# A change to a kernel

A Trainium2 kernel in Tile for eight cores. Each change is traced through the code before it is run; then its result is given, and at the end why.

## The inputs

From the reference program:

~~~python
kernel_name = 'mk_decoder_postln_d1_seqx_r8_07e46f'
~~~

The reference program's inputs, by name, type and shape, before any split over the cores:

~~~text
x: bfloat16 [4, 256, 256]
ctx_1024: bfloat16 [4, 256, 128]
L0_attn_w_qkv: bfloat16 [6144, 256]
L0_attn_w_o: bfloat16 [256, 2048]
L0_xattn_Wq: bfloat16 [128, 128]
L0_xattn_bq: bfloat16 [128]
L0_xattn_Wk: bfloat16 [128, 128]
L0_xattn_bk: bfloat16 [128]
L0_ffn_weight: bfloat16 [256, 256]
L0_ffn_gate_w: bfloat16 [8, 256]
L0_ffn_A_w: bfloat16 [8, 16, 256]
L0_ffn_B_w: bfloat16 [8, 256, 16]
~~~

## The kernel

This version passes the check below. Lines that stand in the diff are not repeated here, as marked.

~~~python
import functools
import numpy as np
import ml_dtypes
import concourse.bass as bass
from concourse import mybir
from concourse.masks import make_identity
from concourse.libnrt import (
    PhysicalAddress,
    get_dma_mask_from_physical,
    logical_to_physical_core_id,
    TRN2_NUM_CORES_PER_NODE,
)
from concourse.kernels.custom_comms.operand import DstId, remote_transfer
BF = mybir.dt.bfloat16
F = mybir.dt.float32
AF = mybir.ActivationFunctionType
ALU = mybir.AluOpType
AX = mybir.AxisListType
NODE = TRN2_NUM_CORES_PER_NODE
EPS = 1e-5
NEG = -1e30
HEADS = 4
CHIP = [list(range(8))]
@functools.cache
def phys_of(node_id):
    return [logical_to_physical_core_id(lg, node_id, trn_type="TRN2") for lg in range(NODE)]
def pick(mask, n, taken=0):
    free = [e for e in range(16) if (mask & ~taken) >> e & 1][:n]
    assert len(free) == n, (hex(mask), hex(taken), n)
    return sum(1 << e for e in free)
def input_shard_spec():
    return {
        "x": ("core_a", None, None),
        "ctx_1024": (("core_a", "core_b"), None, None),
        "L0_attn_w_o": (None, ("core_b", "hbm")),
    }
# ... lines 37 to 51 stand in the diff
    w = ins["L0_attn_w_qkv"]
    x = ins["x"][:, :, :].flatten_outer_dims()
# ... lines 54 to 65 stand in the diff
    ):
        def tp(name="tp"):
# ... lines 68 to 353 stand in the diff
            f2 = mm("f2")
            for t in range(2):
# ... lines 356 to 388 stand in the diff
                gs[:, 1:2],
                gw[:].rearrange("p (e o) -> p e o", o=1).broadcast_to([128, 8, 16]),
                ALU.mult,
                ALU.mult,
# ... lines 393 to 411 stand in the diff
                me = lg % 8
                pd = tab[lg - me]
                pa = PhysicalAddress.from_phys(pd)
                m = pick(get_dma_mask_from_physical(psrc, pd), n_fin)
# ... lines 416 to 426 stand in the diff
                if me == 0:
                    cc.wait_inc(s2, 8 * n_fin, acquire=[every[:]])
        SP.dma_start(out[0:512].rearrange("(r p) d -> p r d", p=128), every[:, 0:4])
        ACT.dma_start(out[512:1024].rearrange("(r p) d -> p r d", p=128), every[:, 4:8])
~~~

## The check

Each version is built for the chip and then run in the instruction-level simulator with its race detector on. The run must end, and the outputs must be finite and agree with the reference within bounds. A version can fail by a data race, a semaphore race, a deadlock, NaN or inf, wrong values, a read of memory that it has not written, or a refusal by the build. The simulator fills memory that was never written with NaN and refuses most reads of bytes that still belong to an earlier tile. Tile gives a tile its slot at its first write; tiles of one tag take their slots in the order in which the code first writes them, while other ready work may be reordered; a deadlock over slots is found when the kernel is built.

## Change 1, to the kernel above

~~~diff
--- before.py
+++ after.py
@@ -37,15 +37,14 @@
 def rope_tables():
     inv = (1.0 / 10000.0 ** (np.arange(0, 128, 2, dtype=np.float32) / 128)).astype(np.float32)
     ang = np.arange(256, dtype=np.float32)[None, :] * np.concatenate([inv, inv])[:, None]
-    sgn = np.where(np.arange(128) < 64, -1.0, 1.0).astype(np.float32)[:, None]
-    return np.cos(ang), np.sin(ang) * sgn
+    return np.concatenate([np.cos(ang), np.sin(ang)], axis=1).astype(ml_dtypes.bfloat16)
 def mask_tables():
     i = np.arange(128)[:, None]
     c = np.arange(128)[None, :]
     ok0 = (c <= i) & (c > i - 64)
     ok1 = ok0 | ((i < 64) & (c > 64 + i))
     z = np.float32(0.0)
-    return np.where(ok0, z, np.float32(NEG)), np.where(ok1, z, np.float32(NEG))
+    return np.concatenate([np.where(o, z, np.float32(NEG)) for o in (ok0, ok1)], axis=1).astype(ml_dtypes.bfloat16)
 def kernel(tc, ins, outs):
     nc = tc.nc
     PE, ACT, DVE, POOL, SP = nc.tensor, nc.scalar, nc.vector, nc.gpsimd, nc.sync
@@ -54,12 +53,6 @@
     wo = ins["L0_attn_w_o"][:, :]
     ctx = ins["ctx_1024"][:, :, :].flatten_outer_dims()
     out = outs[0][:, :, :].flatten_outer_dims()
-    cos, sin = rope_tables()
-    m0, m1 = mask_tables()
-    rope_np = np.concatenate([cos, sin], axis=1).astype(ml_dtypes.bfloat16)
-    mask_np = np.concatenate([m0, m1, m0, m1], axis=1).astype(ml_dtypes.bfloat16)
-    eye = np.eye(256, dtype=np.float32).reshape(2, 128, 256).transpose(1, 0, 2)
-    cen_np = np.stack([eye - 1.0 / 256, eye - 2.0 / 256], axis=1).reshape(128, 1024).astype(ml_dtypes.bfloat16)
     with (
         tc.tile_pool(name="sb", bufs=1) as sb,
         tc.tile_pool(name="ps", bufs=1, space=bass.MemoryType.PSUM) as ps,
@@ -68,286 +61,321 @@
             return ps.tile([128, 1024], BF, name=name, tag="tp", bufs=2)
         def mm(name="mm"):
             return ps.tile([128, 512], F, name=name, tag="mm", bufs=6)
-        ACT.preload_act_table_set("natural_log_exp_and_others")
-        idn = sb.tile([128, 128], BF, name="idn")
+        def S(name, shape, dt=BF):
+            return sb.tile(shape, dt, name=name)
+        def warm(n):
+            acc = mm("warm")
+            for _ in range(n):
+                PE.matmul(acc[:], hot[:, 0:128], hot[:], start=True, stop=True)
+        hot = S("hot", [128, 512])
+        DVE.memset(hot[:], 0.0)
+        idn = S("idn", [128, 128])
         make_identity(nc, idn[:])
-        every = sb.tile([128, 8, 256], BF, name="every")
-        POOL.memset(every[:], 0.0)
-        xn = sb.tile([128, 4, 256], BF, name="xn")
+        xn = S("xn", [128, 4, 256])
         SP.dma_start(xn[:], x.rearrange("(t p) d -> p t d", p=128))
         pid = SP.partition_id()
         j = pid % 4
-        wn = sb.tile([128, 12, 256], BF, name="wn")
+        wn = S("wn", [128, 12, 256])
         for i in range(3):
             SP.dma_start(
                 wn[:, 4 * i : 4 * i + 4, :],
                 w[bass.ds(j * 512 + 2048 * i, 512), :].rearrange("(t p) d -> p t d", p=128),
             )
-        xo = sb.tile([128, 256], BF, name="xo")
+        xo = S("xo", [128, 256])
         SP.dma_start(xo[:], x[bass.ds(j * 128, 128), :])
-        ctxn = sb.tile([128, 2, 128], BF, name="ctxn")
+        won = S("won", [128, 2, 512])
+        SP.dma_start(won[:], wo.rearrange("(t p) i -> p t i", p=128))
+        ctxn = S("ctxn", [128, 2, 128])
         ACT.dma_start(ctxn[:], ctx.rearrange("(t p) d -> p t d", p=128))
-        wqk = sb.tile([128, 2, 128], BF, name="wqk")
+        wqk = S("wqk", [128, 2, 128])
         ACT.dma_start(wqk[:, 0, :], ins["L0_xattn_Wq"][:, :])
         ACT.dma_start(wqk[:, 1, :], ins["L0_xattn_Wk"][:, :])
-        bqk = sb.tile([128, 2], BF, name="bqk")
+        bqk = S("bqk", [128, 2])
         ACT.dma_start(bqk[:, 0:1], ins["L0_xattn_bq"][:].rearrange("(p o) -> p o", o=1))
         ACT.dma_start(bqk[:, 1:2], ins["L0_xattn_bk"][:].rearrange("(p o) -> p o", o=1))
-        rope = sb.tile([128, 2, 256], BF, name="rope")
-        POOL.dma_start(rope[:], nc.inline_tensor(rope_np, name="rope_tab")[:, :].rearrange("p (a n) -> p a n", a=2))
-        mask = sb.tile([128, 512], BF, name="mask")
-        POOL.dma_start(mask[:], nc.inline_tensor(mask_np, name="mask_tab")[:, :])
-        cen = sb.tile([128, 2, 2, 256], BF, name="cen")
-        POOL.dma_start(cen[:], nc.inline_tensor(cen_np, name="cen_tab")[:, :].rearrange("p (a t n) -> p a t n", a=2, t=2))
-        won = sb.tile([128, 2, 512], BF, name="won")
-        POOL.dma_start(won[:], wo.rearrange("(t p) i -> p t i", p=128))
-        fwn = sb.tile([128, 2, 256], BF, name="fwn")
+        ACT.preload_act_table_set("natural_log_exp_and_others")
+        rope = S("rope", [128, 2, 256])
+        POOL.dma_start(rope[:], nc.inline_tensor(rope_tables(), name="rope_tab")[:, :].rearrange("p (a n) -> p a n", a=2))
+        fwn = S("fwn", [128, 2, 256])
         POOL.dma_start(fwn[:], ins["L0_ffn_weight"][:, :].rearrange("(t p) h -> p t h", p=128))
-        an = sb.tile([128, 256], BF, name="an")
+        mask = S("mask", [128, 256])
+        POOL.dma_start(mask[:], nc.inline_tensor(mask_tables(), name="mask_tab")[:, :])
+        an = S("an", [128, 256])
         POOL.dma_start(an[:], ins["L0_ffn_A_w"][:, :, :].flatten_outer_dims())
-        gn = sb.tile([8, 256], BF, name="gn")
+        gn = S("gn", [8, 256])
         POOL.dma_start(gn[:], ins["L0_ffn_gate_w"][:, :])
-        bn = sb.tile([128, 2, 8, 16], BF, name="bn")
+        bn = S("bn", [128, 2, 8, 16])
         for t in range(2):
             POOL.dma_start(bn[:, t], ins["L0_ffn_B_w"][:, t * 128 : t * 128 + 128, :].rearrange("e p r -> p e r"))
+        every = S("every", [128, 8, 256])
+        cen = S("cen", [128, 2, 2, 256])
         C = cen[:, 0]
         IC = cen[:, 1]
-        xT = sb.tile([128, 2, 512], BF, name="xT")
+        DVE.memset(cen[:, 0], -1.0 / 256)
+        DVE.memset(cen[:, 1], -2.0 / 256)
+        for a in range(2):
+            for t in range(2):
+                DVE.tensor_scalar(cen[:, a, t, t * 128 : t * 128 + 128], idn[:], -(a + 1.0) / 256, None, ALU.add)
+        xT = S("xT", [128, 2, 512])
+        wT = S("wT", [128, 3, 2, 512])
+        qk = S("qk", [128, 2, 2, 2, 512])
+        tt1 = S("tt1", [128, 2, 2, 2, 1024])
+        qr = S("qr", [128, 2, 2, 2, 512])
+        v = S("v", [128, 4, 512])
+        vm = S("vm", [128, 2, 512])
+        woT = S("woT", [128, HEADS, 256])
+        yp = S("yp", [128, 4, 2, 128])
+        zr = S("zr", [128, 4, 2, 128])
+        fin = S("fin", [128, 256])
+        oT = S("oT", [128, HEADS, 512])
+        nmax = S("nmax", [128, 4, 4], F)
+        ssum = S("ssum", [128, 4, 4], F)
+        srec = S("srec", [128, 4, 4], F)
+        pe_ = S("pexp", [128, 4, 4, 128])
+        pn = S("pnrm", [128, 4, 4, 128])
+        pT = S("pT", [128, 4, 4, 128])
+        def transpose_w(i):
+            pt = tp()
+            for k in range(2):
+                for t in range(4):
+                    if i == 2:
+                        dst = pt[:, (k * 4 + t) * 128 : (k * 4 + t) * 128 + 128]
+                    else:
+                        g = (k * 2 + t // 2) * 256
+                        dst = pt[:, g : g + 256].rearrange("p (a h f) -> p h a f", h=2, a=2)[:, t % 2]
+                    PE.transpose(dst, wn[:, 4 * i + t, k * 128 : k * 128 + 128], idn[:])
+            DVE.tensor_copy(wT[:, i].rearrange("p k n -> p (k n)"), pt[:])
+        def project(i, hp):
+            for a in range(2):
+                acc = mm()
+                for k in range(2):
+                    o = hp * 256 + a * 128
+                    PE.matmul(acc[:], wT[:, i, k, o : o + 128], xT[:, k, :], start=k == 0, stop=k == 1)
+                ACT.activation(qk[:, i, hp, a, :], acc[:], AF.Copy, scale=(128.0**-0.5 if i == 0 else 1.0))
+        def rotate(i, hp):
+            src = qk[:, i, hp].rearrange("p a (b n) -> p (a b) n", b=2)
+            dst = tt1[:, i, hp].rearrange("p s (g n) -> p s g n", n=256)
+            for s in range(2):
+                DVE.tensor_tensor(dst[:, s], src, rope[:, s : s + 1, :].broadcast_to([128, 4, 256]), ALU.mult)
+            t = tt1[:, i, hp].rearrange("p s (a n) -> p s a n", a=2)
+            POOL.tensor_tensor(qr[:, i, hp, 0], t[:, 0, 0], t[:, 1, 1], ALU.subtract)
+            DVE.tensor_tensor(qr[:, i, hp, 1], t[:, 0, 1], t[:, 1, 0], ALU.add)
+        def project_v():
+            for t in range(4):
+                acc = mm()
+                for k in range(2):
+                    PE.matmul(acc[:], xT[:, k, t * 128 : t * 128 + 128], wT[:, 2, k, :], start=k == 0, stop=k == 1)
+                ACT.copy(v[:, t, :], acc[:])
+            vv = v[:].rearrange("p (b t) n -> p b t n", t=2)
+            SP.dma_start(vm[0:64], vv[0:64, :, 1, :])
+            SP.dma_start(vm[64:128], vv[64:128, :, 0, :])
+        def transpose_wo():
+            pt = tp()
+            for h in range(HEADS):
+                for t in range(2):
+                    PE.transpose(pt[:, h * 256 + t * 128 : h * 256 + t * 128 + 128], won[:, t, h * 128 : h * 128 + 128], idn[:])
+            DVE.tensor_copy(woT[:].rearrange("p h n -> p (h n)"), pt[:])
+        ctxT = S("ctxT", [128, 512])
+        bqkf = S("bqkf", [128, 2], F)
+        cq = S("cq", [128, 2, 256])
+        cmax = S("cmax", [128, 2], F)
+        csum = S("csum", [128, 2], F)
+        crec = S("crec", [128, 2], F)
+        cexp = S("cexp", [128, 2, 256])
+        catt = S("catt", [128, 2, 256])
+        mT = S("mT", [128, 2, 256])
+        ffn = S("ffn", [128, 2, 392])
+        lb = S("lb", [128, 256])
+        bigU = S("bigU", [128, 2, 512])
+        bigF = S("bigF", [128, 2, 392])
+        def ctx_transpose():
+            pt = tp()
+            for t in range(2):
+                PE.transpose(pt[:, t * 128 : t * 128 + 128], ctxn[:, t, :], idn[:])
+                PE.transpose(pt[:, 256 + t * 128 : 256 + t * 128 + 128], wqk[:, t, :], idn[:])
+            DVE.tensor_copy(ctxT[:], pt[:, 0:512])
+            DVE.tensor_copy(bqkf[:], bqk[:])
+        def ctx_project():
+            acc = mm()
+            for t in range(2):
+                PE.matmul(acc[:, t * 256 : t * 256 + 256], ctxT[:, 256 + t * 128 : 384 + t * 128], ctxT[:, 0:256], start=True, stop=True)
+                ACT.activation(cq[:, t, :], acc[:, t * 256 : t * 256 + 256], AF.Identity, bias=bqkf[:, t : t + 1])
+        def ctx_softmax():
+            acc = mm()
+            for t in range(2):
+                PE.matmul(acc[:, t * 256 : t * 256 + 256], cq[:, 0, t * 128 : t * 128 + 128], cq[:, 1, :], start=True, stop=True)
+            DVE.tensor_reduce(cmax[:], acc[:].rearrange("p (t n) -> p t n", t=2), AX.X, ALU.max, negate=True)
+            for t in range(2):
+                ACT.activation(cexp[:, t, :], acc[:, t * 256 : t * 256 + 256], AF.Exp, bias=cmax[:, t : t + 1], accum_out=csum[:, t : t + 1])
+            DVE.reciprocal(crec[:], csum[:])
+            for t in range(2):
+                DVE.scalar_tensor_tensor(catt[:, t, :], cexp[:, t, :], crec[:, t : t + 1], IC[:, t, :], ALU.mult, ALU.add)
+        def ctx_map():
+            acc = mm()
+            for o in range(2):
+                for t in range(2):
+                    PE.matmul(acc[:, o * 256 : o * 256 + 256], C[:, t, o * 128 : o * 128 + 128], catt[:, t, :], start=t == 0, stop=t == 1)
+            ACT.copy(mT[:].rearrange("p t n -> p (t n)"), acc[:])
+        def ffn_mats():
+            acc = mm()
+            for o in range(2):
+                dst = acc[:, o * 256 : o * 256 + 256]
+                for t in range(2):
+                    PE.matmul(dst, fwn[:, t, o * 128 : o * 128 + 128], C[:, t, :], start=t == 0, stop=False)
+                PE.matmul(dst, idn[:], C[:, o, :], start=False, stop=True)
+            ACT.copy(ffn[:, :, 0:256], acc[:].rearrange("p (t n) -> p t n", t=2))
+            pt = tp()
+            for o in range(2):
+                PE.transpose(pt[:, o * 136 : o * 136 + 128], an[:, o * 128 : o * 128 + 128], idn[:])
+                PE.transpose(pt[:, o * 136 + 128 : o * 136 + 136], gn[:, o * 128 : o * 128 + 128], idn[0:8, 0:8])
+            DVE.tensor_copy(ffn[:, :, 256:392], pt[:, 0:272].rearrange("p (t n) -> p t n", t=2))
+        def lora_mats():
+            acc = mm()
+            for t in range(2):
+                PE.matmul(acc[:, 0:256], bn[:, t].rearrange("p e r -> p (e r)"), C[:, t, :], start=t == 0, stop=t == 1)
+            ACT.activation(lb[:], acc[:, 0:256], AF.Copy, scale=16.0)
+        def big_mats():
+            acc = mm()
+            for o in range(2):
+                for t in range(2):
+                    PE.matmul(acc[:, o * 256 : o * 256 + 256], mT[:, t, o * 128 : o * 128 + 128], C[:, t, :], start=t == 0, stop=t == 1)
+            ACT.copy(bigU[:, :, 0:256], acc[:].rearrange("p (t n) -> p t n", t=2))
+            for o in range(2):
+                acc = mm()
+                for t in range(2):
+                    PE.matmul(acc[:, 0:392], mT[:, t, o * 128 : o * 128 + 128], ffn[:, t, :], start=t == 0, stop=t == 1)
+                if o == 0:
+                    DVE.tensor_copy(bigF[:, o, :], acc[:, 0:392])
+                else:
+                    ACT.copy(bigF[:, o, :], acc[:, 0:392])
+        def scores(u):
+            hp, b = divmod(u, 2)
+            acc = mm("S")
+            PE.matmul(acc[:], idn[:], mask[:].rearrange("p (o n) -> p o n", o=1).broadcast_to([128, 2, 256]), start=True, stop=False, skip_group_check=True)
+            g = dict(start=False, stop=True, skip_group_check=True)
+            for o, qa, qn, ka, kn, c in ((0, 0, 128, 0, 128, 0), (0, 128, 128, 128, 64, 128), (0, 128, 64, 64, 64, 192), (64, 192, 64, 192, 64, 192)):
+                for a in range(2):
+                    for hl in range(2):
+                        P = slice(hl * 64, hl * 64 + 64)
+                        q = qr[P, 0, hp, a, b * 256 + qa : b * 256 + qa + qn]
+                        kk = qr[P, 1, hp, a, b * 256 + ka : b * 256 + ka + kn]
+                        PE.matmul(acc[o : o + qn, hl * 256 + c : hl * 256 + c + kn], q, kk, **g)
+            return acc
+        def softmax(u, acc):
+            DVE.tensor_reduce(nmax[:, u], acc[:].rearrange("p (t n) -> p t n", t=4), AX.X, ALU.max, negate=True)
+            for t in range(4):
+                ACT.activation(
+                    pe_[:, u, t, :], acc[:, t * 128 : t * 128 + 128], AF.Exp, bias=nmax[:, u, t : t + 1], accum_out=ssum[:, u, t : t + 1]
+                )
+        def normalize(u):
+            DVE.reciprocal(srec[:, u], ssum[:, u])
+            for t in range(4):
+                DVE.tensor_scalar(pn[:, u, t, :], pe_[:, u, t, :], srec[:, u, t : t + 1], None, ALU.mult)
+            pt = tp("pT")
+            for t in range(4):
+                PE.transpose(pt[:, t * 128 : t * 128 + 128], pn[:, u, t, :], idn[:])
+            DVE.tensor_copy(pT[:, u].rearrange("p t n -> p (t n)"), pt[:, 0:512])
+        def apply_v(u):
+            hp, b = divmod(u, 2)
+            acc = mm("O")
+            for hl in range(2):
+                h = 2 * hp + hl
+                hs = slice(h * 128, h * 128 + 128)
+                o0 = hl * 256
+                pa, pb = pT[:, u, 2 * hl, :], pT[:, u, 2 * hl + 1, :]
+                va, vb = v[:, 2 * b, hs], v[:, 2 * b + 1, hs]
+                PE.matmul(acc[:, o0 : o0 + 128], va, pa, start=True, stop=True)
+                PE.matmul(acc[:, o0 + 128 : o0 + 192], vm[:, b, hs], pb[:, 0:64], start=True, stop=True)
+                PE.matmul(acc[:, o0 + 192 : o0 + 256], vb, pb[:, 64:128], start=True, stop=True)
+            ACT.copy(oT[:, 2 * hp : 2 * hp + 2, b * 256 : b * 256 + 256], acc[:].rearrange("p (h n) -> p h n", h=2))
+        def output_y(b):
+            acc = mm("Y")
+            for t in range(2):
+                for h in range(HEADS):
+                    PE.matmul(
+                        acc[:, t * 256 : t * 256 + 256],
+                        woT[:, h, t * 128 : t * 128 + 128],
+                        oT[:, h, b * 256 : b * 256 + 256],
+                        start=h == 0,
+                        stop=h == HEADS - 1,
+                    )
+            DVE.tensor_copy(yp[:, 2 * b : 2 * b + 2].rearrange("p c t n -> p t c n"), acc[:].rearrange("p (t c n) -> p t c n", t=2, c=2))
+        def send_y(b, cc, sem):
+            for arm in tc.SwitchCoreId([mybir.EngineType.Pool], n=4 * NODE):
+                lg, psrc = arm.logical % NODE, arm.pa.phys
+                tab = phys_of(arm.node_id_4 & 1)
+                me = lg % 4
+                taken, tr = 0, []
+                for i in (2 * b, 2 * b + 1):
+                    pd = tab[lg - me + i]
+                    m = pick(get_dma_mask_from_physical(psrc, pd), 8, taken)
+                    taken |= m
+                    pa = PhysicalAddress.from_phys(pd)
+                    tr.append(
+                        remote_transfer(
+                            dst_ids=[DstId(rid=pa.rid, pnc=pa.pnc)], dma_engine_mask=m, remote_sem=sem.sem, src=yp[:, i], dst=zr[:, me]
+                        )
+                    )
+                cc.remote_dma_fused(tr)
+        warm(5)
         pt = tp()
         for k in range(2):
             for t in range(4):
                 PE.transpose(pt[:, (k * 4 + t) * 128 : (k * 4 + t) * 128 + 128], xn[:, t, k * 128 : k * 128 + 128], idn[:])
         DVE.tensor_copy(xT[:].rearrange("p k n -> p (k n)"), pt[:])
-        wT = sb.tile([128, 2, 1536], BF, name="wT")
-        qk = sb.tile([128, 2, HEADS, 512], BF, name="qk")
-        qs = sb.tile([128, 2, HEADS, 512], BF, name="qs")
-        t1 = sb.tile([128, 2, HEADS, 512], BF, name="t1")
-        t2 = sb.tile([128, 2, HEADS, 512], BF, name="t2")
-        qr = sb.tile([128, 2, HEADS, 512], BF, name="qr")
-        v = sb.tile([128, 4, 512], BF, name="v")
-        def transpose_w(i):
-            pt = tp()
-            for k in range(2):
-                for t in range(4):
-                    PE.transpose(
-                        pt[:, (k * 4 + t) * 128 : (k * 4 + t) * 128 + 128],
-                        wn[:, 4 * i + t, k * 128 : k * 128 + 128],
-                        idn[:],
-                    )
-            DVE.tensor_copy(wT[:, :, i * 512 : i * 512 + 512], pt[:].rearrange("p (k n) -> p k n", k=2))
-        def project_qk(i):
-            for h in range(HEADS):
-                acc = mm()
-                for k in range(2):
-                    PE.matmul(
-                        acc[:],
-                        wT[:, k, i * 512 + h * 128 : i * 512 + h * 128 + 128],
-                        xT[:, k, :],
-                        start=k == 0,
-                        stop=k == 1,
-                    )
-                ACT.activation(qk[:, i, h, :], acc[:], AF.Copy, scale=(128.0**-0.5 if i == 0 else 1.0))
-                if h % 2 == 1:
-                    hh = slice(h - 1, h + 1)
-                    SP.dma_start(qs[0:64, i, hh, :], qk[64:128, i, hh, :])
-                    SP.dma_start(qs[64:128, i, hh, :], qk[0:64, i, hh, :])
-        def rotate(i, hp):
-            hh = slice(2 * hp, 2 * hp + 2)
-            vw = lambda a: a[:, i, hh, :].rearrange("p h (b n) -> p (h b) n", b=2)
-            tab = lambda a: rope[:, a : a + 1, :].broadcast_to([128, 4, 256])
-            DVE.tensor_tensor(vw(t1), vw(qk), tab(0), ALU.mult)
-            DVE.tensor_tensor(vw(t2), vw(qs), tab(1), ALU.mult)
-            DVE.tensor_tensor(vw(qr), vw(t1), vw(t2), ALU.add)
+        ctx_transpose()
+        ctx_project()
         transpose_w(0)
-        project_qk(0)
+        ctx_softmax()
+        project(0, 0)
         transpose_w(1)
-        project_qk(1)
+        project(1, 0)
+        rotate(0, 0)
+        rotate(1, 0)
+        project(0, 1)
+        project(1, 1)
         transpose_w(2)
-        for t in range(4):
-            acc = mm()
-            for k in range(2):
-                PE.matmul(acc[:], xT[:, k, t * 128 : t * 128 + 128], wT[:, k, 1024:1536], start=k == 0, stop=k == 1)
-            ACT.copy(v[:, t, :], acc[:])
-        vm = sb.tile([128, 2, 512], BF, name="vm")
-        vv = v[:].rearrange("p (b t) n -> p b t n", t=2)
-        SP.dma_start(vm[0:64], vv[0:64, :, 1, :])
-        SP.dma_start(vm[64:128], vv[64:128, :, 0, :])
-        woT = sb.tile([128, HEADS, 256], BF, name="woT")
-        pt = tp()
-        for h in range(HEADS):
-            for t in range(2):
-                PE.transpose(pt[:, h * 256 + t * 128 : h * 256 + t * 128 + 128], won[:, t, h * 128 : h * 128 + 128], idn[:])
-        DVE.tensor_copy(woT[:].rearrange("p h n -> p (h n)"), pt[:])
-        ctxT = sb.tile([128, 256], BF, name="ctxT")
-        wqkT = sb.tile([128, 256], BF, name="wqkT")
-        pt = tp()
-        for t in range(2):
-            PE.transpose(pt[:, t * 128 : t * 128 + 128], ctxn[:, t, :], idn[:])
-            PE.transpose(pt[:, 256 + t * 128 : 256 + t * 128 + 128], wqk[:, t, :], idn[:])
-        DVE.tensor_copy(ctxT[:], pt[:, 0:256])
-        DVE.tensor_copy(wqkT[:], pt[:, 256:512])
-        bqkf = sb.tile([128, 2], F, name="bqkf")
-        POOL.tensor_copy(bqkf[:], bqk[:])
-        acc = mm()
-        cq = sb.tile([128, 2, 256], BF, name="cq")
-        for t in range(2):
-            PE.matmul(acc[:, t * 256 : t * 256 + 256], wqkT[:, t * 128 : t * 128 + 128], ctxT[:], start=True, stop=True)
-            ACT.activation(cq[:, t, :], acc[:, t * 256 : t * 256 + 256], AF.Identity, bias=bqkf[:, t : t + 1])
-        acc = mm()
-        for t in range(2):
-            PE.matmul(acc[:, t * 256 : t * 256 + 256], cq[:, 0, t * 128 : t * 128 + 128], cq[:, 1, :], start=True, stop=True)
-        cmax = sb.tile([128, 2], F, name="cmax")
-        DVE.tensor_reduce(cmax[:], acc[:].rearrange("p (t n) -> p t n", t=2), AX.X, ALU.max, negate=True)
-        cexp = sb.tile([128, 2, 256], BF, name="cexp")
-        csum = sb.tile([128, 2], F, name="csum")
-        for t in range(2):
-            ACT.activation(cexp[:, t, :], acc[:, t * 256 : t * 256 + 256], AF.Exp, bias=cmax[:, t : t + 1], accum_out=csum[:, t : t + 1])
-        crec = sb.tile([128, 2], F, name="crec")
-        DVE.reciprocal(crec[:], csum[:])
-        catt = sb.tile([128, 2, 256], BF, name="catt")
-        for t in range(2):
-            DVE.scalar_tensor_tensor(catt[:, t, :], cexp[:, t, :], crec[:, t : t + 1], IC[:, t, :], ALU.mult, ALU.add)
-        acc = mm()
-        mT = sb.tile([128, 2, 256], BF, name="mT")
-        for o in range(2):
-            for t in range(2):
-                PE.matmul(acc[:, o * 256 : o * 256 + 256], C[:, t, o * 128 : o * 128 + 128], catt[:, t, :], start=t == 0, stop=t == 1)
-        ACT.copy(mT[:].rearrange("p t n -> p (t n)"), acc[:])
-        ffn = sb.tile([128, 2, 392], BF, name="ffn")
-        acc = mm()
-        for o in range(2):
-            dst = acc[:, o * 256 : o * 256 + 256]
-            for t in range(2):
-                PE.matmul(dst, fwn[:, t, o * 128 : o * 128 + 128], C[:, t, :], start=t == 0, stop=False)
-            PE.matmul(dst, idn[:], C[:, o, :], start=False, stop=True)
-        ACT.copy(ffn[:, :, 0:256], acc[:].rearrange("p (t n) -> p t n", t=2))
-        pt = tp()
-        for o in range(2):
-            PE.transpose(pt[:, o * 136 : o * 136 + 128], an[:, o * 128 : o * 128 + 128], idn[:])
-            PE.transpose(pt[:, o * 136 + 128 : o * 136 + 136], gn[:, o * 128 : o * 128 + 128], idn[0:8, 0:8])
-        DVE.tensor_copy(ffn[:, :, 256:392], pt[:, 0:272].rearrange("p (t n) -> p t n", t=2))
-        acc = mm()
-        for t in range(2):
-            PE.matmul(acc[:, 0:256], bn[:, t].rearrange("p e r -> p (e r)"), C[:, t, :], start=t == 0, stop=t == 1)
-        lb = sb.tile([128, 256], BF, name="lb")
-        ACT.activation(lb[:], acc[:, 0:256], AF.Copy, scale=16.0)
-        bigU = sb.tile([128, 2, 512], BF, name="bigU")
-        bigF = sb.tile([128, 2, 392], BF, name="bigF")
-        POOL.tensor_copy(bigU[:, :, 256:512], C)
-        acc = mm()
-        for o in range(2):
-            for t in range(2):
-                PE.matmul(acc[:, o * 256 : o * 256 + 256], mT[:, t, o * 128 : o * 128 + 128], C[:, t, :], start=t == 0, stop=t == 1)
-        ACT.copy(bigU[:, :, 0:256], acc[:].rearrange("p (t n) -> p t n", t=2))
-        for o in range(2):
-            acc = mm()
-            for t in range(2):
-                PE.matmul(acc[:, 0:392], mT[:, t, o * 128 : o * 128 + 128], ffn[:, t, :], start=t == 0, stop=t == 1)
-            ACT.copy(bigF[:, o, :], acc[:, 0:392])
-        yp = sb.tile([128, 4, 2, 128], BF, name="yp")
-        zr = sb.tile([128, 4, 2, 128], BF, name="zr")
-        fin = sb.tile([128, 256], BF, name="fin")
-        oT = sb.tile([128, HEADS, 512], BF, name="oT")
-        nmax = sb.tile([128, 2, 8], F, name="nmax")
-        ssum = sb.tile([128, 2, 8], F, name="ssum")
-        srec = sb.tile([128, 2, 8], F, name="srec")
-        pe_ = sb.tile([128, 2, 8, 128], BF, name="pexp")
-        pn = sb.tile([128, 2, 8, 128], BF, name="pnrm")
-        pT = sb.tile([128, 2, 8, 128], BF, name="pT")
         with tc.collective(replica_groups=CHIP, shared_outs=[zr[:], every[:]], sems=2) as cc:
             s1, s2 = cc.sems
-            for i in range(2):
-                rotate(i, 0)
-            for i in range(2):
-                rotate(i, 1)
-            for b in range(2):
-                for hp in range(2):
-                    acc = mm("S")
-                    PE.matmul(acc[:], idn[:], mask[:], start=True, stop=False, skip_group_check=True)
-                    for hl in range(2):
-                        h = 2 * hp + hl
-                        q = qr[:, 0, h, b * 256 : b * 256 + 256]
-                        kk = qr[:, 1, h, b * 256 : b * 256 + 256]
-                        s0 = hl * 256
-                        g = dict(start=False, stop=True, skip_group_check=True)
-                        PE.matmul(acc[:, s0 : s0 + 128], q[:, 0:128], kk[:, 0:128], **g)
-                        s0 += 128
-                        PE.matmul(acc[:, s0 : s0 + 64], q[:, 128:256], kk[:, 128:192], **g)
-                        PE.matmul(acc[0:64, s0 + 64 : s0 + 128], q[:, 128:192], kk[:, 64:128], **g)
-                        PE.matmul(acc[64:128, s0 + 64 : s0 + 128], q[:, 192:256], kk[:, 192:256], **g)
-                    sl = slice(4 * hp, 4 * hp + 4)
-                    DVE.tensor_reduce(nmax[:, b, sl], acc[:].rearrange("p (t n) -> p t n", t=4), AX.X, ALU.max, negate=True)
-                    for t in range(4):
-                        i = 4 * hp + t
-                        ACT.activation(
-                            pe_[:, b, i, :],
-                            acc[:, t * 128 : t * 128 + 128],
-                            AF.Exp,
-                            bias=nmax[:, b, i : i + 1],
-                            accum_out=ssum[:, b, i : i + 1],
-                        )
-                    DVE.reciprocal(srec[:, b, sl], ssum[:, b, sl])
-                    for t in range(4):
-                        i = 4 * hp + t
-                        DVE.tensor_scalar(pn[:, b, i, :], pe_[:, b, i, :], srec[:, b, i : i + 1], None, ALU.mult)
-                pt = tp("pT")
-                for i in range(8):
-                    PE.transpose(pt[:, i * 128 : i * 128 + 128], pn[:, b, i, :], idn[:])
-                DVE.tensor_copy(pT[:, b].rearrange("p t n -> p (t n)"), pt[:])
-                for hp in range(2):
-                    acc = mm("O")
-                    for hl in range(2):
-                        h = 2 * hp + hl
-                        hs = slice(h * 128, h * 128 + 128)
-                        o0 = hl * 256
-                        pa, pb = pT[:, b, 2 * h, :], pT[:, b, 2 * h + 1, :]
-                        va, vb = v[:, 2 * b, hs], v[:, 2 * b + 1, hs]
-                        PE.matmul(acc[:, o0 : o0 + 128], va, pa, start=True, stop=True)
-                        PE.matmul(acc[:, o0 + 128 : o0 + 192], vm[:, b, hs], pb[:, 0:64], start=True, stop=True)
-                        PE.matmul(acc[:, o0 + 192 : o0 + 256], vb, pb[:, 64:128], start=True, stop=True)
-                    ACT.copy(oT[:, 2 * hp : 2 * hp + 2, b * 256 : b * 256 + 256], acc[:].rearrange("p (h n) -> p h n", h=2))
-                acc = mm("Y")
-                for t in range(2):
-                    for h in range(HEADS):
-                        PE.matmul(
-                            acc[:, t * 256 : t * 256 + 256],
-                            woT[:, h, t * 128 : t * 128 + 128],
-                            oT[:, h, b * 256 : b * 256 + 256],
-                            start=h == 0,
-                            stop=h == HEADS - 1,
-                        )
-                DVE.tensor_copy(
-                    yp[:, 2 * b : 2 * b + 2].rearrange("p c t n -> p t c n"),
-                    acc[:].rearrange("p (t c n) -> p t c n", t=2, c=2),
-                )
-            n_eng = 4
-            for arm in tc.SwitchCoreId([mybir.EngineType.Pool], n=4 * NODE):
-                lg, psrc = arm.logical % NODE, arm.pa.phys
-                tab = phys_of(arm.node_id_4 & 1)
-                me = lg % 4
-                taken, tr = 0, []
-                for i in range(4):
-                    pd = tab[lg - me + i]
-                    m = pick(get_dma_mask_from_physical(psrc, pd), n_eng, taken)
-                    taken |= m
-                    pa = PhysicalAddress.from_phys(pd)
-                    tr.append(
-                        remote_transfer(
-                            dst_ids=[DstId(rid=pa.rid, pnc=pa.pnc)],
-                            dma_engine_mask=m,
-                            remote_sem=s1.sem,
-                            src=yp[:, i],
-                            dst=zr[:, me],
-                        )
-                    )
-                cc.remote_dma_fused(tr)
-            cc.wait_inc(s1, 4 * n_eng, acquire=[zr[:]])
+            a0 = scores(0)
+            a1 = scores(1)
+            softmax(0, a0)
+            rotate(0, 1)
+            project_v()
+            softmax(1, a1)
+            normalize(0)
+            rotate(1, 1)
+            transpose_wo()
+            normalize(1)
+            a2 = scores(2)
+            a3 = scores(3)
+            softmax(2, a2)
+            apply_v(0)
+            softmax(3, a3)
+            normalize(2)
+            apply_v(1)
+            ctx_map()
+            apply_v(2)
+            normalize(3)
+            output_y(0)
+            POOL.memset(every[:], 0.0)
+            send_y(0, cc, s1)
+            apply_v(3)
+            output_y(1)
+            send_y(1, cc, s1)
+            ffn_mats()
+            POOL.tensor_scalar(bigU[:, :, 256:512], C, EPS**0.5, None, ALU.mult)
+            lora_mats()
+            big_mats()
             zps = mm("z")
+            for t in range(2):
+                PE.matmul(zps[:, t * 128 : t * 128 + 128], xo[:, t * 128 : t * 128 + 128], idn[:], start=True, stop=False, skip_group_check=True)
+            epsq = S("epsq", [128, 1], F)
+            DVE.memset(epsq[:], EPS * EPS)
+            cc.wait_inc(s1, 32, acquire=[zr[:]])
             for p in range(4):
-                PE.matmul(zps[:, 0:256], idn[:], zr[:, p].rearrange("p t n -> p (t n)"), start=p == 0, stop=False, skip_group_check=True)
-            for t in range(2):
-                PE.matmul(zps[:, t * 128 : t * 128 + 128], xo[:, t * 128 : t * 128 + 128], idn[:], start=False, stop=True, skip_group_check=True)
-            zT = sb.tile([128, 2, 128], BF, name="zT")
+                PE.matmul(zps[:, 0:256], idn[:], zr[:, p].rearrange("p t n -> p (t n)"), start=False, stop=p == 3, skip_group_check=True)
+            zT = S("zT", [128, 2, 128])
             ACT.copy(zT[:, 0, :], zps[:, 0:128])
             DVE.tensor_copy(zT[:, 1, :], zps[:, 128:256])
             f1 = mm("f1")
@@ -356,33 +384,28 @@
                 PE.matmul(f1[:], zT[:, t, :], bigU[:, t, :], start=t == 0, stop=t == 1)
             for t in range(2):
                 PE.matmul(f2[:, 0:392], zT[:, t, :], bigF[:, t, :], start=t == 0, stop=False, skip_group_check=True)
-            junk = sb.tile([128, 256], BF, name="junk")
-            su = sb.tile([128, 8], F, name="su")
-            ACT.activation(junk[:], f1[:, 0:256], AF.Square, accum_out=su[:, 0:1])
-            st = sb.tile([128, 6], F, name="st")
-            ag = sb.tile([128, 2], F, name="ag")
-            DVE.bn_stats(st[:], f1[:, 256:512])
-            DVE.bn_aggr(ag[:], st[:])
+            junk = S("junk", [128, 512])
+            su = S("su", [128, 8], F)
+            ACT.activation(junk[:], f1[:], AF.Square, accum_out=su[:, 0:1])
             gt = f2[:, 384:392]
-            mx = sb.tile([128, 8], F, name="mx")
+            mx = S("mx", [128, 8], F)
             DVE.max(mx[:], gt)
-            gm = sb.tile([128, 8], F, name="gm")
+            gm = S("gm", [128, 8], F)
             DVE.tensor_scalar(gm[:], gt, mx[:, 0:1], None, ALU.subtract)
-            msk = sb.tile([128, 8], F, name="msk")
+            msk = S("msk", [128, 8], F)
             DVE.tensor_scalar(msk[:], gt, mx[:, 1:2], None, ALU.is_ge)
-            e1 = sb.tile([128, 1], F, name="e1")
-            DVE.tensor_scalar(e1[:], ag[:, 1:2], EPS, EPS, ALU.add, ALU.mult)
-            v2 = sb.tile([128, 4], F, name="v2")
-            DVE.scalar_tensor_tensor(v2[:, 0:1], su[:, 0:1], 1.0 / 256, e1[:], ALU.mult, ALU.add)
-            ACT.activation(v2[:, 1:2], v2[:, 0:1], AF.Ln)
+            v2 = S("v2", [128, 4], F)
+            ACT.activation(v2[:, 1:2], su[:, 0:1], AF.Ln, scale=1.0 / 256, bias=epsq[:])
             ACT.activation(v2[:, 2:3], v2[:, 1:2], AF.Exp, scale=-0.5)
-            ge = sb.tile([128, 8], F, name="ge")
+            ge = S("ge", [128, 8], F)
             ACT.activation(ge[:], gm[:], AF.Exp, scale=v2[:, 2:3])
-            gw = sb.tile([128, 8], F, name="gw")
-            gs = sb.tile([128, 2], F, name="gs")
+            e2 = S("e2", [128, 1], F)
+            DVE.tensor_scalar(e2[:], su[:, 0:1], EPS / 256, EPS**3, ALU.mult, ALU.add)
+            gw = S("gw", [128, 8], F)
+            gs = S("gs", [128, 2], F)
             DVE.scalar_tensor_tensor(gw[:], ge[:], 1.0, msk[:], ALU.mult, ALU.mult, accum_out=gs[:, 0:1])
             DVE.reciprocal(gs[:, 1:2], gs[:, 0:1])
-            tt = sb.tile([128, 8, 16], BF, name="tt")
+            tt = S("tt", [128, 8, 16])
             DVE.scalar_tensor_tensor(
                 tt[:],
                 f2[:, 256:384].rearrange("p (e r) -> p e r", e=8),
@@ -393,19 +416,16 @@
             )
             pt = tp("tT")
             PE.transpose(pt[:, 0:128], tt[:].rearrange("p e r -> p (e r)"), idn[:])
-            tT = sb.tile([128, 128], BF, name="tT")
+            tT = S("tT", [128, 128])
             DVE.tensor_copy(tT[:], pt[:, 0:128])
             PE.matmul(f2[:, 0:256], tT[:], lb[:], start=False, stop=True, skip_group_check=True)
-            ACT.activation(junk[:], f2[:, 0:256], AF.Square, accum_out=su[:, 1:2])
-            e2 = sb.tile([128, 1], F, name="e2")
-            DVE.tensor_scalar(e2[:], v2[:, 0:1], EPS, None, ALU.mult)
-            v3 = sb.tile([128, 4], F, name="v3")
-            DVE.scalar_tensor_tensor(v3[:, 0:1], su[:, 1:2], 1.0 / 256, e2[:], ALU.mult, ALU.add)
-            ACT.activation(v3[:, 1:2], v3[:, 0:1], AF.Ln)
+            ACT.activation(junk[:, 0:256], f2[:, 0:256], AF.Square, accum_out=su[:, 1:2])
+            v3 = S("v3", [128, 4], F)
+            ACT.activation(v3[:, 1:2], su[:, 1:2], AF.Ln, scale=1.0 / 256, bias=e2[:])
             ACT.activation(v3[:, 2:3], v3[:, 1:2], AF.Exp, scale=-0.5)
             ACT.activation(fin[:, 0:128], f2[:, 0:128], AF.Copy, scale=v3[:, 2:3])
             DVE.tensor_scalar(fin[:, 128:256], f2[:, 128:256], v3[:, 2:3], None, ALU.mult)
-            n_fin = 4
+            n_fin = 8
             for arm in tc.SwitchCoreId([mybir.EngineType.Pool], n=4 * NODE):
                 lg, psrc = arm.logical % NODE, arm.pa.phys
                 tab = phys_of(arm.node_id_4 & 1)
@@ -416,11 +436,7 @@
                 cc.remote_dma_fused(
                     [
                         remote_transfer(
-                            dst_ids=[DstId(rid=pa.rid, pnc=pa.pnc)],
-                            dma_engine_mask=m,
-                            remote_sem=s2.sem,
-                            src=fin[:],
-                            dst=every[:, me],
+                            dst_ids=[DstId(rid=pa.rid, pnc=pa.pnc)], dma_engine_mask=m, remote_sem=s2.sem, src=fin[:], dst=every[:, me]
                         )
                     ]
                 )
~~~

### Trace

1. Hunks in order.
 - Table functions now return bf16 tables: rope [128,512] with unsigned sin, mask [128,256].
 - The host-built centring table is dropped.
 - `S` and `warm` are new; `hot` is zeroed.
 - `won` moves to the SP queue. `cen` is built by DVE from `idn`.
 - `wT` is [128,3,2,512] with q/k columns reordered per head pair.
 - `qk`, `tt1` and `qr` carry a half index `a`; the `qs` swap DMAs go.
 - `scores` uses 64-partition operands.
 - `every` is memset inside the collective.
 - `send_y` sends twice, with 8 engines per transfer.
 - The `zps` residual comes first, before the `zr` terms.
 - `bn_stats` is replaced by a scaled half of `bigU`; `e2` is recomputed and `epsq` is new.
 - `n_fin` goes from 4 to 8.

2. Are the centring values the same? The lines are `DVE.memset(cen[:, 0], -1.0 / 256)` and, for each a and t, `idn[:]` plus `-(a + 1.0) / 256` into columns t*128..t*128+127. For a=0, t=0 the block becomes eye - 1/256; for a=1, t=1 it is eye - 2/256. Row t*128+p has its one at column t*128+p, as in the removed numpy stack. All of `cen` is written before `IC` and `C` are read.

3. Weight layout. For i=0, k=1, t=3: g = (2+1)*256 = 768, and the view `"p (a h f) -> p h a f"` at h=1 gives columns 768 + a*128 + 64 + f. Runs are 64 bf16 elements, even and 4-byte aligned, so the warning about paired transpose words is met. `project` takes o = hp*256 + a*128, so `qk[:, i, hp, a, :]` holds partitions hl*64+f for feature half a. Row p of the rope table uses frequency p%64, which equals f for both heads.

4. Rotation. `dst[:, s]` is [128,4,256], with groups (a,b). `t[:, 0, 0]` is cos times half 0 and `t[:, 1, 1]` is sin times half 1; their difference is the first rotated half. The other line adds cos times half 1 and sin times half 0. This equals the signed table with swapped halves. POOL touches SBUF only, so its operands are legal.

5. Scores, u=0: hp=0, b=0. One bank holds `acc`. The mask matmul has `start=True` over 512 columns with M=128, so all bits are set. The next lines are
 `P = slice(hl * 64, hl * 64 + 64)` and
 `PE.matmul(acc[o : o + qn, hl * 256 + c : hl * 256 + c + kn], q, kk, **g)`.
 Trip 1: a=0, hl=0, rows 0–63, output partitions 0–127, columns 0–127. Trip 2: a=0, hl=1, rows 64–127, partitions 0–127, columns 256–383 of the same bank. Trip 3: a=1, hl=0, rows 0–63, columns 0–127. A middle trip (tuple 3, a=1, hl=0) writes partitions 0–63, columns 192–255 from rows 0–63. The last trip (tuple 4, a=1, hl=1) writes partitions 64–127, columns 448–511 from rows 64–127. The index arithmetic matches the removed score blocks.

6. Are trips 1 and 2 ordered? Both are TensorE instructions and nothing waits between them. The row tile comes from the operands' start partition, 0 or 64, so the two use different row groups. The Trainium skill's PSUM page says different row tiles may not access one bank at the same time, that software must keep them apart, and that such writes into one bank × quadrant raise the collision error. Its tensor engine page says matmuls in distinct row groups overlap, starting about 4 ns apart. Queue order gives pc-ordered starts and ends, not separation, and Tile adds no wait between these two matmuls, which write one tile. The removed code used all 128 rows for each score matmul, so it had no such pair. Disjoint columns do not help, because the bank and quadrants are shared. This is an unordered bank conflict, repeated for every u.

7. Softmax and after. For u=1, hp=0 and b=1; for u=2, hp=1 and b=0. `output_y(0)` follows `apply_v(0)` and `apply_v(2)`; `output_y(1)` follows `apply_v(1)` and `apply_v(3)`. All four heads of each batch are written first.

8. Exchange counts. `send_y(0)` reaches group cores 0 and 1, `send_y(1)` reaches 2 and 3, so each core receives from four sources at 8 engines: 32, matching `cc.wait_inc(s1, 32, ...)`. The last wait is 8*8 = 64, from eight senders. Two disjoint picks of 8 use 16 engines, as four picks of 4 did; the masks are not printed.

9. `POOL.memset(every[:], 0.0)` now stands after entry to the collective, though other cores write `every[:, me]` of core 0. Does `s1` order it? Only cores 0–3 wait on core 0's group; cores 4–7 do not. The printed lines show only the collective's own readiness handling between a core 4–7 write and that memset, and where that signal sits is not shown. This one stays open.

10. Residual sum. The lines are
 `PE.matmul(zps[:, t * 128 : t * 128 + 128], xo[...], idn[:], start=True, stop=False, ...)`
 for t=0, then t=1. Trip t=0 writes columns 0–127 and sets their bits. Trip t=1 has `start=True` in the same bank and all four quadrants, so the bits of all 512 columns clear, then those of 128–255 are set. The `zr` matmul for p=0 has `start=False` over columns 0–255: columns 128–255 add, but 0–127 overwrite. The residual of features 0–127 is lost; p=1, 2 and 3 then add normally. `zT[:, 0, :]` lacks `x`, which gives finite but wrong outputs. The bit rule is on the PSUM page, and `skip_group_check=True` changes no bits.

11. Statistics. Columns 256–511 of `f1` are sqrt(EPS) times centred z, so `su` is 256*(var_u + EPS*var). With bias EPS² this equals the old `v2`. `e2` = su*EPS/256 + EPS³ equals the old product. `bias=epsq[:]` is written by a memset first. Nothing is wrong here.

12. PSUM slots: six `mm` banks and two `tp` banks make eight, as before. `a0`/`a1` and `a2`/`a3` are live in pairs and their readers come later without a cycle.

13. Weighing. Two faults stand: concurrent row tiles writing one bank in `scores`, and the second `start=True` in `zps`. The second certainly spoils values, but it comes at the end. The first is met at the first score block, on every schedule, and belongs to the race detector's field. The forecast is a PSUM bank conflict in `scores`; should the simulator not model row-tile concurrency, wrong values would follow from `zps`.

Verdict before the run: it fails with a data race (chance of passing: 4 in 100).

### Result

The version failed with a data race.

~~~text
concourse.bass_interp.WorkerRaceCondition: Worker process crashed during simulation: 1 (exit code 1), 2 (exit code 1), 3 (exit code 1), 4 (exit code 1), 5 (exit code 1), 6 (exit code 1), 8 (exit code 1)
Worker 1 raised bass_rust.PsumBankConflict: PSUM bank conflict (core 0): PE WRITE(S_290) and the earlier PE WRITE(S_290) both use PSUM bank 3, partitions 0-31, and nothing orders them: the earlier instruction is PE instruction #128 and engine PE is only synchronized with PE instructions through #90. PSUM collision: two Tensor Engine matmuls from different row tiles (stationary operands at SBUF partitions 0 and 64, tiling mode 64x128) write the same PSUM bank quadrant (partitions 0-127 and 0-127) without ordering. The PE array runs different row tiles of one tiling mode concurrently; on trn2 th [cut]
Prior Instruction I-292 :  PE Matmult wait:S[Pool_88]>=6 out=[dt.float32@S_290_set:[[512, 128], [1, 128]]] in=[dt.bfloat16@qr_153_set+2048:[[4096, 64], [1, 128]], dt.bfloat16@qr_153_set:[[4096, 64], [1, 128]]] start_tensor_calc=False stop_tensor_calc=True tile_size=(64, 128) tile_position=(0, 0) ldweights=False  layer=timed_kernel
Current Instruction I-293 :  PE Matmult out=[dt.float32@S_290_set+256:[[512, 128], [1, 128]]] in=[dt.bfloat16@qr_153_set+264192:[[4096, 64], [1, 128]], dt.bfloat16@qr_153_set+262144:[[4096, 64], [1, 128]]] start_tensor_calc=False stop_tensor_calc=True tile_size=(64, 128) tile_position=(64, 0) ldweights=False  layer=timed_kernel
Prior Instruction Traceback:
File "kernel.py", line 340, in kernel
a0 = scores(0)
File "kernel.py", line 262, in scores
PE.matmul(acc[o : o + qn, hl * 256 + c : hl * 256 + c + kn], q, kk, **g)
~~~

## Trying a fix

Step 6 found it: #128 is I-292 (`hl` 0, rows 0), I-293 is `hl` 1, rows 64, both on bank 3; the message's end is cut. Here each 64-row tile gets its own bank. Step 10's second `start=True` and step 9's `every` memset, likewise unordered by printed lines, are mended too.

~~~diff
--- before.py
+++ after.py
@@ -251,6 +251,7 @@
         def scores(u):
             hp, b = divmod(u, 2)
-            acc = mm("S")
-            PE.matmul(acc[:], idn[:], mask[:].rearrange("p (o n) -> p o n", o=1).broadcast_to([128, 2, 256]), start=True, stop=False, skip_group_check=True)
+            acc = [mm("S"), mm("S")]
+            for hl in range(2):
+                PE.matmul(acc[hl][:, 0:256], idn[:], mask[:], start=True, stop=False, skip_group_check=True)
             g = dict(start=False, stop=True, skip_group_check=True)
             for o, qa, qn, ka, kn, c in ((0, 0, 128, 0, 128, 0), (0, 128, 128, 128, 64, 128), (0, 128, 64, 64, 64, 192), (64, 192, 64, 192, 64, 192)):
@@ -260,11 +261,12 @@
                         q = qr[P, 0, hp, a, b * 256 + qa : b * 256 + qa + qn]
                         kk = qr[P, 1, hp, a, b * 256 + ka : b * 256 + ka + kn]
-                        PE.matmul(acc[o : o + qn, hl * 256 + c : hl * 256 + c + kn], q, kk, **g)
+                        PE.matmul(acc[hl][o : o + qn, c : c + kn], q, kk, **g)
             return acc
         def softmax(u, acc):
-            DVE.tensor_reduce(nmax[:, u], acc[:].rearrange("p (t n) -> p t n", t=4), AX.X, ALU.max, negate=True)
+            for hl in range(2):
+                DVE.tensor_reduce(nmax[:, u, 2 * hl : 2 * hl + 2], acc[hl][:, 0:256].rearrange("p (t n) -> p t n", t=2), AX.X, ALU.max, negate=True)
             for t in range(4):
                 ACT.activation(
-                    pe_[:, u, t, :], acc[:, t * 128 : t * 128 + 128], AF.Exp, bias=nmax[:, u, t : t + 1], accum_out=ssum[:, u, t : t + 1]
+                    pe_[:, u, t, :], acc[t // 2][:, t % 2 * 128 : t % 2 * 128 + 128], AF.Exp, bias=nmax[:, u, t : t + 1], accum_out=ssum[:, u, t : t + 1]
                 )
         def normalize(u):
@@ -336,4 +338,5 @@
         project(1, 1)
         transpose_w(2)
+        POOL.memset(every[:], 0.0)
         with tc.collective(replica_groups=CHIP, shared_outs=[zr[:], every[:]], sems=2) as cc:
             s1, s2 = cc.sems
@@ -359,5 +362,4 @@
             normalize(3)
             output_y(0)
-            POOL.memset(every[:], 0.0)
             send_y(0, cc, s1)
             apply_v(3)
@@ -370,5 +372,5 @@
             zps = mm("z")
             for t in range(2):
-                PE.matmul(zps[:, t * 128 : t * 128 + 128], xo[:, t * 128 : t * 128 + 128], idn[:], start=True, stop=False, skip_group_check=True)
+                PE.matmul(zps[:, t * 128 : t * 128 + 128], xo[:, t * 128 : t * 128 + 128], idn[:], start=t == 0, stop=False, skip_group_check=True)
             epsq = S("epsq", [128, 1], F)
             DVE.memset(epsq[:], EPS * EPS)
~~~

Each score bank now receives one 64-row tile after its full-height mask matmul, so no two row tiles meet. Two score blocks hold four of the six `mm` banks, and each reader comes before the write that needs its slot, so no slot cycle appears. `zps` keeps the bits of columns 0 to 127, and `every` is zeroed before entry. The remaining risk is a value or exchange fault that the crash hid. Chance of passing: 83 in 100.

The patched version passed the check.

The run confirms that the patched version passes the simulator's check; it was not run on a chip. The two banks per score block cure the row-tile fault and add no wait between the heads. Each block now holds two half-used banks and takes two reductions. No run tested the `zps` hunk or the `every` hunk alone; the latter takes back the change's later memset, and its need is not proven.

## Why change 1 failed

The deciding rule is in the message and on the Trainium skill's PSUM page: matmuls of different row tiles may not write one bank and quadrant at once, and disjoint columns do not help. Before the change each score matmul contracted over all 128 rows, so queue order was enough.

A chip would be harmed: the PSUM page reports error 1004 for two such writes at four or more fp32 columns per matmul, and these write 64 or 128.

The trace in hindsight. Step 6 decided it, building on step 5's trips: trips 1 and 2 are the reported pair, and "repeated for every u" holds, since each of the four calls put both `hl` in one `acc`. Step 10 is right by the PSUM page's bit rule, but the failing run stopped earlier, so its wrong values were never seen; the patched version mends it with `start=t == 0`. Step 9's doubt is still open, because the patched version moved the memset and no run tested it where the change had put it. Step 8's counts hold.

To carry over. When a change splits a matmul's contraction across start partitions such as 0 and 64, check that matmuls of different row tiles do not write the same PSUM bank quadrant unordered, even at disjoint columns.
